# A change to a kernel

A Trainium2 kernel in raw Bass. Each change is traced through the code before it is run; then its result is given, and at the end why.

## The inputs

From the reference program:

~~~python
kernel_name = 'mk_dlrm_tower_d1_rec_r8_039e06'
~~~

The reference program's inputs, by name, type and shape:

~~~text
dense_ctx: float32 [512, 16]
ids: int32 [512, 32]
tbl_0: float32 [125000, 64]
tbl_1: float32 [1000, 64]
tbl_2: float32 [1250, 64]
tbl_3: float32 [125000, 64]
tbl_4: float32 [12500, 64]
tbl_5: float32 [1000, 64]
tbl_6: float32 [1000, 64]
tbl_7: float32 [1250, 64]
tbl_8: float32 [12500, 64]
tbl_9: float32 [1250, 64]
tbl_10: float32 [1250, 64]
tbl_11: float32 [125000, 64]
tbl_12: float32 [1250, 64]
tbl_13: float32 [1250, 64]
tbl_14: float32 [1000, 64]
tbl_15: float32 [1250, 64]
tbl_16: float32 [12500, 64]
tbl_17: float32 [1000, 64]
tbl_18: float32 [1000, 64]
tbl_19: float32 [1250, 64]
tbl_20: float32 [1000, 64]
tbl_21: float32 [12500, 64]
tbl_22: float32 [1250, 64]
tbl_23: float32 [12500, 64]
tbl_24: float32 [12500, 64]
tbl_25: float32 [1250, 64]
tbl_26: float32 [1250, 64]
tbl_27: float32 [1000, 64]
tbl_28: float32 [12500, 64]
tbl_29: float32 [1250, 64]
tbl_30: float32 [1250, 64]
tbl_31: float32 [1000, 64]
W_top1: float32 [272, 512]
b_top1: float32 [512]
W_top2: float32 [512, 256]
b_top2: float32 [256]
W_top3: float32 [256, 1]
L0_rec_W0: float32 [128, 1024]
L0_rec_b0: float32 [128]
L0_rec_W1: float32 [128, 4096]
L0_rec_b1: float32 [128]
~~~

## The kernel

This version passes the check below. Lines that stand in the diff are not repeated here, as marked.

~~~python
from contextlib import ExitStack
import numpy as np
import concourse.bass as bass
from concourse import mybir
B, F, DE, H = 512, 32, 64, 128
P = 128
# ... lines 7 to 47 stand in the diff
    with ExitStack() as ctx:
        def sb(name, shape, dt=f32):
# ... lines 50 to 95 stand in the diff
        b64 = sb("b64", [P, 2])
        bt1s, bt2s, wt3s = sb("bt1s", [P, 4]), sb("bt2s", [P, 2]), sb("wt3s", [P, 2])
        psum = ctx.enter_context(nc.psum_tensor("psum", [P, 8, 512], f32))
        bank = [psum[:, i, :] for i in range(8)]
        ids_in, cross_in, near_in, small_in = sem("ids_in"), sem("cross_in"), sem("near_in"), sem("small_in")
        w1_in = [sem(f"w1_in{i}") for i in range(4)]
        w0z_in, mlp_in = sem("w0z_in"), sem("mlp_in")
        id_zero, id_done = sem("id_zero"), sem("id_done")
        gathered = [sem(f"gathered{i}") for i in range(NQ)]
# ... lines 105 to 136 stand in the diff
            sp.dma_start(idx[:, :, :], ids).then_inc(ids_in, 16)
            sp.dma_start(CROSS, cross_a).then_inc(cross_in, 16)
            sp.dma_start(CROSS_B, cross_b).then_inc(cross_in, 16)
# ... lines 140 to 162 stand in the diff
        @block.gpsimd
        def _(pool):
            pool.memset(ident[:, :], 0.0).then_inc(id_zero, 1)
            pool.wait_ge(id_zero, 1)
            pool.affine_select(out=ident[:, :], in_=ident[:, :], compare_op=ALU.not_equal, fill=1.0, base=0,
                               pattern=[[-1, P]], channel_multiplier=1).then_inc(id_done, 1)
            pool.wait_ge(ids_in, 16)
            for c in range(NC):
                if c >= 2:
                    pool.wait_ge(wrapped, c - 1)
                for f in range(F):
                    if c and f % 8 == 0:
                        pool.wait_ge(gathered[f // 8], 128 * c)
                    if c >= 2 and f % 4 == 0:
                        pool.wait_ge(x_mm, NG * (c - 2) + f // 4 + 1)
                    pool.indirect_dma_start(
                        out=XG[:, c % 2, f, :], out_offset=None, in_=tables[f],
                        in_offset=bass.IndirectOffsetOnAxis(ap=idx[:, c, f:f + 1], axis=0),
                    ).then_inc(gathered[f // 8], 16)
        @block.vector
        def _(dve):
# ... lines 184 to 234 stand in the diff
                v.tensor_copy(in_main(at, [[2 * XW, BP], [NS + F, 2], [1, NS]]),
                              in_main(at + HF, [[2 * XW, BP], [NS, 2], [1, NS]])).then_inc(xt_full, 1)
                dve.wait_ge(xt_full, c + 1)
            def products(c, k):
# ... lines 239 to 267 stand in the diff
                    products(c + 1, 0)
            for k in (1, 3):
                dve.wait_ge(h1_mm, k + 1)
                v.tensor_scalar(H1[:, k, :], bank[k], bt1s[:, k:k + 1], 0.0, ALU.add, ALU.max).then_inc(h1_ev, 1)
            dve.wait_ge(h2_mm, 2)
            v.tensor_scalar(H2[:, 1, :], bank[5], bt2s[:, 1:2], 0.0, ALU.add, ALU.max).then_inc(h2_ev, 1)
        @block.scalar
        def _(act):
# ... lines 276 to 282 stand in the diff
                act.dma_start(dst, src).then_inc(small_in, 16)
            for m in range(F):
                act.wait_ge(v_mm, m + 1)
# ... lines 286 to 296 stand in the diff
                xt = XT[:, c % 2]
                at = NS + 4 * g
                copy(xt[0:64, :, at:at + 4], src[0:64, 0:BP, :])
                n = 4 if g < NG - 1 else 3
                last = copy(xt[64:128, :, at + 1:at + 1 + n], src[64:128, BP:P, 0:n])
# ... lines 302 to 350 stand in the diff
            act.wait_ge(h2_mm, 1)
            a.activation(H2[:, 0, :], bank[4], ACT.Relu, bias=bt2s[:, 0:1]).then_inc(h2_ev, 1)
            act.wait_ge(y_mm, 1)
            copy(Y[:, :], bank[6][0:1, :]).then_inc(y_ev, 1)
        @block.tensor
        def _(pe):
            mm, transpose = nc.tensor.matmul, nc.tensor.transpose
            for n in range(2 * F):
                m = n % F
                if n == 0:
# ... lines 361 to 383 stand in the diff
                if g % 2 and g < 7:
                    pe.wait_ge(gathered[g // 2 + 1], 128 * (c + 1))
                if g == 7:
                    pe.wait_ge(wrapped, c + 1)
                if (use := ("x", c, g)) in pair_before:
                    pe.wait_ge(*pair_out[pair_before[use]])
                for i in range(4):
                    last = transpose(bank[pair_bank[use]][:, i * P:(i + 1) * P],
                                     XG[:, c % 2, 4 * g + i:4 * g + i + 2, :].rearrange("p f d -> p (f d)"), ident[:, :])
                last.then_inc(x_mm, 1)
# ... lines 394 to 479 stand in the diff
                mm(bank[k], WT1[:, 1, cols], ZT[:, 1, :], start=False, stop=False)
                mm(bank[k], WT1C[:, cols], CTX[:, :], start=False, stop=True).then_inc(h1_mm, 1)
            pe.wait_ge(h1_ev, 4)
            for n in range(2):
                for k in range(4):
                    last = mm(bank[4 + n], WT2[:, k, n * P:(n + 1) * P], H1[:, k, :], start=k == 0, stop=k == 3)
                last.then_inc(h2_mm, 1)
            pe.wait_ge(h2_ev, 2)
            for k in range(2):
                last = mm(bank[6][0:1, :], wt3s[:, k:k + 1], H2[:, k, :], start=k == 0, stop=k == 1)
            last.then_inc(y_mm, 1)
def kernel(**inputs):
    import concourse.bacc as bacc
    from concourse.bass_utils import run_bass_kernel_spmd
# ... lines 494 to 509 stand in the diff
        "b0": a["L0_rec_b0"].reshape(H, 1), "b1": a["L0_rec_b1"].reshape(H, 1),
        "ctxt": a["dense_ctx"].T, "wt1": a["W_top1"], "bt1": a["b_top1"].reshape(4, P).T,
        "wt2": a["W_top2"], "bt2": a["b_top2"].reshape(2, P).T, "wt3": a["W_top3"].reshape(2, P).T,
    }
    arrays = {n: np.ascontiguousarray(x) for n, x in arrays.items()}
    nc = bacc.Bacc("TRN2", target_bir_lowering=False, num_devices=1)
    d = {n: nc.dram_tensor(f"in_{n}", x.shape, mybir.dt.from_np(x.dtype), kind="ExternalInput").ap()
         for n, x in arrays.items()}
    out = nc.dram_tensor("out", (B, 1), mybir.dt.float32, kind="ExternalOutput").ap()
    build(nc, d["ids"], [d[f"tbl_{f}"] for f in range(F)], d["near_a"], d["near_b"], d["cross_a"], d["cross_b"],
          d["w1t"], d["w0z"], d["b0"], d["b1"], d["ctxt"], d["wt1"], d["bt1"], d["wt2"], d["bt2"], d["wt3"], out)
    r = run_bass_kernel_spmd(nc, [{f"in_{n}": x for n, x in arrays.items()}], core_ids=[0])
    return r.results[0]["out"]
~~~

## The check

Each version is built for the chip and then run in the instruction-level simulator with its race detector on. The run must end, and the outputs must be finite and agree with the reference within bounds. A version can fail by a data race, a semaphore race, a deadlock, NaN or inf, wrong values, a read of memory that it has not written, or a refusal by the build. The simulator fills memory that was never written with NaN and refuses most reads of bytes that still belong to an earlier tile.

## Change 1, to the kernel above

~~~diff
--- before.py
+++ after.py
@@ -7,41 +7,39 @@
 NC = B // P
 HF = F // 2
 NS = HF // 2
-NN = 2 * (NS * HF + NS)
 NX = HF * HF
-NL = NN + 1
+NBK = 2 * NS
+BW = HF + 4
+NP = NBK * BW
+NQ = 4
+CW = NP // NQ
+TB = HF + 1
+NT = NBK // NQ * TB
+NN = NT + 1
 BP = P // 2
 KB = 4
 NK = BP // KB
-CL = 2 * P
-CX = CL + F
-NP = CX + F
 XW = HF + NS
 PPS = 3
 F1, F2 = 512, 256
 DC = 16
-NQ = 4
 NG = 8
-XK = 7
-NDT = F // 2 + 2
+NDT = (NN + 3) // 4
+DK = 9
 def bank_uses():
-    pair, seven = [("x", 0, g) for g in range(NG)], []
+    uses = [("x", 0, g) for g in range(NG)]
     for c in range(NC):
         for k in range(NK):
-            d = [("d", 0, n) for n in range(3 * k, 3 * k + 3)] if c == 0 and 3 * k < NDT else []
-            pair += d[:1]
-            if k:
-                pair.append(("t", c, k - 1))
-                seven.append(("t2", c, k - 1))
-            pair += d[1:]
-            if c < NC - 1 and XK <= k < XK + NG:
-                pair.append(("x", c + 1, k - XK))
-        pair.append(("t", c, NK - 1))
-        seven.append(("t2", c, NK - 1))
-        if c:
-            seven.append(("z0", c - 1, 0))
-    seven.append(("z0", NC - 1, 0))
-    return pair, {u: n for n, u in enumerate(seven)}
+            if c == 0:
+                uses += [("d", 0, n) for n in coefficient_groups(k)]
+            if c < NC - 1 and k % 2:
+                uses.append(("x", c + 1, k // 2))
+    return uses
+def coefficient_groups(k):
+    if k < DK:
+        return range(0)
+    first = 2 * (k - DK)
+    return range(first, NDT if k == NK - 1 else first + 2)
 def build(nc, ids, tables, near_a, near_b, cross_a, cross_b, w1t, w0z, b0, b1, ctxt, wt1, bt1, wt2, bt2, wt3, out):
     f32, i32 = mybir.dt.float32, mybir.dt.int32
     ALU, ACT = mybir.AluOpType, mybir.ActivationFunctionType
@@ -50,46 +48,38 @@
             return ctx.enter_context(nc.sbuf_tensor(name, shape, dt))
         def sem(name):
             return ctx.enter_context(nc.semaphore(name))
-        xt_n, t_n, t2_n = BP * 2 * XW, 2 * F * P, 2 * F * F
-        T_AT = 2 * xt_n
-        T2_AT = T_AT + 2 * t_n
-        MAIN_N = T2_AT + 2 * t2_n
-        F_AT, W1_AT = T_AT + t_n, T2_AT
-        D_AT = F_AT - F * NL
-        assert F_AT + F * NX <= T2_AT and W1_AT + F * H <= MAIN_N and D_AT >= xt_n
+        xt_n, u_n = BP * 2 * XW, CW * P
+        U_AT = 2 * xt_n
+        D_AT = U_AT + u_n
+        MAIN_N = U_AT + 2 * u_n
         main = sb("main", [P, MAIN_N])
-        XT = main[:, 0:T_AT].rearrange("p (c b m) -> p c b m", c=2, m=2 * XW)
-        T = main[:, T_AT:T2_AT].rearrange("p (c t n b) -> p c t n b", c=2, t=2, b=BP)
-        T2 = main[:, T2_AT:MAIN_N].rearrange("p (c m b) -> p c m b", c=2, b=BP)
-        FX = main[:, F_AT:F_AT + F * NX].rearrange("p (m n) -> p m n", m=F)
-        D = main[:, D_AT:F_AT].rearrange("p (m n) -> p m n", m=F)
-        W1T = main[:, W1_AT:W1_AT + F * H].rearrange("p (m o) -> p m o", m=F)
-        H2 = main[:, 0:2 * B].rearrange("p (k b) -> p k b", k=2)
-        wt = T_AT + t_n
-        WT1 = main[:, wt:wt + 2 * F1].rearrange("p (k n) -> p k n", k=2)
-        WT1C = main[0:DC, wt + 2 * F1:wt + 3 * F1]
-        WT2 = main[:, wt + 3 * F1:wt + 3 * F1 + 4 * F2].rearrange("p (k n) -> p k n", k=4)
+        XT = main[:, 0:U_AT].rearrange("p (c b m) -> p c b m", c=2, m=2 * XW)
+        U = main[:, U_AT:MAIN_N].rearrange("p (c n h b) -> p c n h b", c=2, h=2, b=BP)
+        W1T = main[:, U_AT:U_AT + F * H].rearrange("p (m o) -> p m o", m=F)
+        near_at = U_AT + F * H
+        NEAR, NEAR_B = [main[:, near_at + i * NQ * NN:near_at + (i + 1) * NQ * NN].rearrange("p (q n) -> p q n", q=NQ)
+                        for i in range(2)]
+        cross_at = near_at + 2 * NQ * NN
+        CROSS, CROSS_B = [main[:, cross_at + i * NX:cross_at + (i + 1) * NX] for i in range(2)]
+        assert cross_at + 2 * NX <= D_AT and NN <= CW
+        D = main[:, D_AT:D_AT + NN * P].rearrange("p (n q m) -> p n q m", q=NQ, m=F)
+        coef = sb("coef", [P, NN * H])
+        DT = coef[:, :].rearrange("p (n o) -> p n o", o=H)
+        FX = coef[:, 0:F * NX].rearrange("p (m n) -> p m n", m=F)
         def in_main(at, dims):
             return bass.AP(main[:, 0:1].tensor, at, [[MAIN_N, P]] + dims)
+        def in_fx(at, dims):
+            return bass.AP(coef[:, 0:1].tensor, at, [[NN * H, P]] + dims)
         PP = sb("PP", [P, PPS, KB, NP])
-        U = sb("U", [P, 2, 2 * CL])
-        U2 = sb("U2", [P, 2, 2 * 2 * F])
-        DT = sb("DT", [P, F, 2, H])
-        DLT = sb("DLT", [P, 8, H])
-        GL = sb("GL", [P, 2, 8, BP])
-        GG = sb("GG", [P, 2, 8, BP])
         W0Z = sb("W0Z", [P, 8, H])
         ZT = sb("ZT", [P, 2, B])
         XG = sb("XG", [P, 2, F + 1, DE])
+        WT1, WT1C, WT2 = sb("WT1", [P, 2, F1]), sb("WT1C", [DC, F1]), sb("WT2", [P, 4, F2])
         H1 = XG[:, 0, 0:F, :].rearrange("p f d -> p (f d)").rearrange("p (k b) -> p k b", k=4)
-        DL = GL[:, :, :, :].rearrange("p a m b -> p (a m b)").rearrange("p (m q r) -> p m q r", m=8, q=4)
-        gg = GG[:, :, :, :].rearrange("p a m b -> p (a m b)")
-        NEAR, NEAR_B = gg[:, 0:NN], gg[:, NL:NL + NN]
-        B0_NEAR, NEAR_L = gg[:, NN:NL], gg[:, 0:NL]
-        zt = ZT[:, :, :].rearrange("p z b -> p (z b)")
-        CROSS, CROSS_B = zt[:, 0:NX], zt[:, NX:2 * NX]
+        spent = PP[:, 0:2].rearrange("p s b n -> p (s b n)")
+        H2 = spent[:, 0:2 * B].rearrange("p (k b) -> p k b", k=2)
+        Y = spent[0:1, 2 * B:3 * B]
         CTX = sb("CTX", [DC, B])
-        Y = U[0:1, 0, :]
         ident = sb("ident", [P, P])
         idx = sb("idx", [P, NC, F], i32)
         b0s, b1s = sb("b0s", [P, 1]), sb("b1s", [P, 1])
@@ -105,32 +95,26 @@
         zeroed = sem("zeroed")
         cross_sum, near_sum, b_sum = sem("cross_sum"), sem("near_sum"), sem("b_sum")
         v_mm, v_ev = sem("v_mm"), sem("v_ev")
-        moved, left = sem("moved"), sem("left")
+        moved = sem("moved")
         dt_mm = sem("dt_mm")
         pair_act, pair_dve = sem("pair_act"), sem("pair_dve")
         x_mm = sem("x_mm")
-        b7_ev = sem("b7_ev")
         xt_full, wrapped = sem("xt_full"), sem("wrapped")
-        pp_ready = sem("pp_ready")
+        pp_ready, e_ready = sem("pp_ready"), sem("e_ready")
         t_mm, u_ev = sem("t_mm"), sem("u_ev")
-        tr_mm = sem("tr_mm")
-        g_in = sem("g_in")
-        z1_mm, z1_ev, z0_mm, z0_ev = sem("z1_mm"), sem("z1_ev"), sem("z0_mm"), sem("z0_ev")
+        z_mm, z_ev = sem("z_mm"), sem("z_ev")
         h1_mm, h1_ev, h2_mm, h2_ev = sem("h1_mm"), sem("h1_ev"), sem("h2_mm"), sem("h2_ev")
         y_mm, y_ev, out_done = sem("y_mm"), sem("y_ev"), sem("out_done")
-        pair_uses, use7 = bank_uses()
+        pair_uses = bank_uses()
         pair_bank, pair_out, counts = {}, {}, {pair_act: 0, pair_dve: 0}
         for i, use in enumerate(pair_uses):
-            by = pair_dve if use[0] == "d" and use[2] % 3 != 1 else pair_act
+            by = pair_dve if use[0] == "d" and use[2] % 2 else pair_act
             counts[by] += 1
             pair_bank[use] = 4 + i % 2
             pair_out[use] = by, counts[by]
         pair_before = dict(zip(pair_uses[2:], pair_uses))
         def coefficient_slot(n):
-            if n < F // 2:
-                return DT[:, 2 * n:2 * n + 2, :, :].rearrange("p a b o -> p (a b o)")
-            n -= F // 2
-            return DLT[:, 4 * n:4 * n + 4, :].rearrange("p a o -> p (a o)")
+            return coef[:, 4 * n * H:min(4 * n + 4, NN) * H]
         block = ctx.enter_context(nc.Block())
         @block.sync
         def _(sp):
@@ -140,23 +124,9 @@
             for i in range(4):
                 sp.dma_start(W1T[:, 8 * i:8 * i + 8, :], w1t[:, 8 * i:8 * i + 8, :]).then_inc(w1_in[i], 16)
             sp.dma_start(W0Z[:, :, :], w0z).then_inc(w0z_in, 16)
-            for c in range(NC):
-                sp.wait_ge(b7_ev, use7["t2", c, NK - 1] + 1)
-                if c:
-                    sp.wait_ge(z0_mm, c)
-                else:
-                    sp.wait_ge(dt_mm, NDT)
-                for q in range(4):
-                    for h in range(2):
-                        for dst, r in ((GL, 0), (GG, F)):
-                            sp.dma_start(
-                                dst[32 * q:32 * q + 32, h, :, :],
-                                T2[64 * h + r:64 * h + r + F, c % 2, 8 * q:8 * q + 8, :],
-                            ).then_inc(g_in, 16)
-                if c == NC - 1:
-                    sp.dma_start(WT1, wt1[0:2 * P, :].rearrange("(k p) n -> p k n", p=P)).then_inc(mlp_in, 16)
-                    sp.dma_start(WT1C, wt1[2 * P:, :]).then_inc(mlp_in, 16)
-                    sp.dma_start(WT2, wt2.rearrange("(k p) n -> p k n", p=P)).then_inc(mlp_in, 16)
+            sp.dma_start(WT1[:, :, :], wt1[0:2 * P, :].rearrange("(k p) n -> p k n", p=P)).then_inc(mlp_in, 16)
+            sp.dma_start(WT1C[:, :], wt1[2 * P:, :]).then_inc(mlp_in, 16)
+            sp.dma_start(WT2[:, :, :], wt2.rearrange("(k p) n -> p k n", p=P)).then_inc(mlp_in, 16)
             sp.wait_ge(y_ev, 1)
             sp.dma_start(out.rearrange("b o -> o b"), Y[:, :]).then_inc(out_done, 16)
             sp.wait_ge(out_done, 16)
@@ -184,51 +154,55 @@
             v = nc.vector
             dve.wait_ge(cross_in, 32)
             v.tensor_tensor(CROSS, CROSS, CROSS_B, ALU.add).then_inc(cross_sum, 1)
-            v.memset(PP[:, :, :, CL + 2 * NS:CL + 2 * NS + 1], 1.0).then_inc(zeroed, 1)
-            v.memset(PP[:, :, :, CL + 2 * NS + 1:CX], 0.0).then_inc(zeroed, 1)
-            v.memset(DL[:, :, :, 2 * NS + 1:F], 0.0).then_inc(zeroed, 1)
+            ends = PP[:, :, :, :].rearrange("p s b (n w) -> p (s b) n w", w=BW)
+            v.memset(ends[:, :, 0:1, BW - 1], 1.0).then_inc(zeroed, 1)
+            v.memset(ends[:, :, 1:NBK, BW - 1], 0.0).then_inc(zeroed, 1)
+            v.memset(NEAR[:, 1:NQ, NT:NN], 0.0).then_inc(zeroed, 1)
             dve.wait_ge(near_in, 48)
-            tiles, tiles_b = [x[:, 0:CL].rearrange("p (g n) -> p g n", g=2)[:, :, HF:] for x in (NEAR, NEAR_B)]
-            v.tensor_tensor(tiles, tiles, tiles_b, ALU.add).then_inc(near_sum, 1)
-            v.tensor_tensor(NEAR[:, CL:], NEAR[:, CL:], NEAR_B[:, CL:], ALU.add).then_inc(near_sum, 1)
+            for q, n in ((0, HF), (1, 0)):
+                v.tensor_tensor(NEAR[:, q::2, n:NT], NEAR[:, q::2, n:NT], NEAR_B[:, q::2, n:NT], ALU.add).then_inc(near_sum, 1)
             dve.wait_ge(small_in, 96)
             v.tensor_scalar_mul(b64[:, 0:1], b0s[:, :], float(DE)).then_inc(b_sum, 1)
             v.tensor_scalar_mul(b64[:, 1:2], b1s[:, :], float(DE)).then_inc(b_sum, 1)
             def move(half, second):
                 if half == 0:
-                    m0, col, mm, jj, ss = HF, 0, 1, NX + HF, (NX if second else HF)
-                    base = F_AT
+                    m0, mm, jj, ss = HF, 1, NX + HF, (NX if second else HF)
+                    base = 0
                 else:
-                    m0, col, mm, jj, ss = 0, P, HF, NX + 1, (NX if second else 1)
-                    base = F_AT + HF * NX
+                    m0, mm, jj, ss = 0, HF, NX + 1, (NX if second else 1)
+                    base = HF * NX
                 turn = 1 if half else -1
                 for s in range(1 if second else 0, NS + 1):
                     if s == NS:
-                        parts, at = ((0, NS),), D_AT + m0 * NL + CL + half * NS
+                        parts = (0, 4), (4, NS)
                     else:
                         cut = HF - s if half else s
-                        parts, at = ((0, cut), (cut, HF)), D_AT + m0 * NL + col + s * HF
+                        parts = (0, cut), (cut, HF)
                     for j0, j1 in parts:
                         if j1 == j0:
                             continue
-                        d = in_main(at + j0, [[NL, HF], [1, j1 - j0]])
+                        if s == NS:
+                            q, n, step = 2 * half + j0 // 4, HF, TB
+                        else:
+                            q, n, step = 2 * half + s // 4, s % 4 * TB + j0, 1
+                        d = in_main(D_AT + n * P + q * F + m0, [[1, HF], [step * P, j1 - j0]])
                         other = (j0 + turn * s) % HF
                         off = base + j0 * (jj - ss) + other * ss
-                        last = v.tensor_tensor(d, d, in_main(off, [[mm, HF], [jj, j1 - j0]]), ALU.add)
-                last.then_inc(moved, 1)
+                        last = v.tensor_tensor(d, d, in_fx(off, [[mm, HF], [jj, j1 - j0]]), ALU.add)
+                        if (s, j1) == (NS, NS):
+                            last.then_inc(moved, 1)
+                        yield
+            def moves(half):
+                yield from move(half, False)
+                dve.wait_ge(moved, 3 - 2 * half)
+                yield from move(half, True)
             def wrap_field(c):
                 dve.wait_ge(gathered[0], 128 * (c + 1))
                 v.tensor_copy(XG[:, c % 2, F, :], XG[:, c % 2, 0, :]).then_inc(wrapped, 1)
-            for n, half in enumerate((1, 0)):
-                dve.wait_ge(v_ev, F + HF * (n + 1))
-                move(half, False)
-                dve.wait_ge(moved, 2 * n + 1)
-                move(half, True)
-                if n == 0:
-                    wrap_field(0)
-            dve.wait_ge(moved, 4)
-            v.tensor_copy(DL[:, :, :, 0:2 * NS + 1],
-                          D[:, :, CL:].rearrange("p (q m) r -> p m q r", q=4)).then_inc(left, 1)
+            dve.wait_ge(v_ev, F + HF)
+            for _ in moves(1):
+                pass
+            wrap_field(0)
             def repeat(c):
                 dve.wait_ge(*pair_out["x", c, NG - 1])
                 at = (c % 2) * xt_n
@@ -239,29 +213,32 @@
                 n = NK * c + k
                 if n >= PPS:
                     dve.wait_ge(t_mm, n - PPS + 1)
-                pp = PP[:, n % PPS]
+                pp = PP[:, n % PPS].rearrange("p b (s w) -> p b s w", w=BW)
                 x0 = (c % 2) * xt_n + KB * k * 2 * XW + NS
                 for g in range(2):
                     at = x0 + g * HF
-                    v.tensor_tensor(pp[:, :, g * P:(g + 1) * P].rearrange("p b (s j) -> p b s j", s=NS),
+                    v.tensor_tensor(pp[:, :, g * NS:(g + 1) * NS, 0:HF],
                                     in_main(at, [[2 * XW, KB], [0, NS], [1, HF]]),
                                     in_main(at, [[2 * XW, KB], [2 * g - 1, NS], [1, HF]]), ALU.mult)
-                x = XT[:, c % 2, KB * k:KB * k + KB, NS:NS + F]
-                v.tensor_copy(pp[:, :, CX:NP], x)
-                x = x.rearrange("p b (g m) -> p b g m", g=2)
-                v.tensor_tensor(pp[:, :, CL:CL + 2 * NS].rearrange("p b (g m) -> p b g m", g=2),
+                x = XT[:, c % 2, KB * k:KB * k + KB, NS:NS + F].rearrange("p b (g m) -> p b g m", g=2)
+                v.tensor_tensor(pp[:, :, :, HF].rearrange("p b (g m) -> p b g m", g=2),
                                 x[:, :, :, 0:NS], x[:, :, :, NS:HF], ALU.mult).then_inc(pp_ready, 1)
             repeat(0)
             products(0, 0)
+            rest = moves(0)
+            dve.wait_ge(v_ev, 2 * F)
             for c in range(NC):
                 for k in range(1, NK):
                     products(c, k)
                     if c == 0:
-                        for n in range(3 * k - 3, min(3 * k, NDT)):
+                        for _ in range(4):
+                            next(rest, None)
+                        for n in coefficient_groups(k):
                             if pair_out["d", 0, n][0] is pair_dve:
                                 dve.wait_ge(dt_mm, n + 1)
-                                v.tensor_copy(coefficient_slot(n), bank[pair_bank["d", 0, n]]).then_inc(pair_dve, 1)
-                    if k == XK + NG - 2 and c < NC - 1:
+                                slot = coefficient_slot(n)
+                                v.tensor_copy(slot, bank[pair_bank["d", 0, n]][:, 0:slot.shape[1]]).then_inc(pair_dve, 1)
+                    if k == NK - 2 and c < NC - 1:
                         wrap_field(c + 1)
                 if c < NC - 1:
                     repeat(c + 1)
@@ -276,7 +253,7 @@
             a = nc.scalar
             def copy(dst, src):
                 return a.activation(dst, src, ACT.Copy)
-            for dst, src in ((NEAR, near_a), (NEAR_B, near_b), (B0_NEAR, b0)):
+            for dst, src in ((NEAR[:, :, 0:NT], near_a), (NEAR_B[:, :, 0:NT], near_b), (NEAR[:, 0, NT:NN], b0)):
                 act.dma_start(dst, src).then_inc(near_in, 16)
             for dst, src in ((b0s[:, :], b0), (b1s[:, :], b1), (bt1s[:, :], bt1), (bt2s[:, :], bt2),
                              (wt3s[:, :], wt3), (CTX[:, :], ctxt)):
@@ -286,11 +263,13 @@
                 copy(FX[:, m, :], bank[m % 4][:, 0:NX]).then_inc(v_ev, 1)
             for m in range(F):
                 act.wait_ge(v_mm, F + m + 1)
-                copy(D[:, m, :], bank[m % 4][:, 0:NL]).then_inc(v_ev, 1)
+                copy(D[:, :, :, m].rearrange("p n q -> p q n"),
+                     bank[m % 4][:, 0:NQ * NN].rearrange("p (q n) -> p q n", q=NQ)).then_inc(v_ev, 1)
             def dt_out(n):
                 if pair_out["d", 0, n][0] is pair_act:
                     act.wait_ge(dt_mm, n + 1)
-                    copy(coefficient_slot(n), bank[pair_bank["d", 0, n]]).then_inc(pair_act, 1)
+                    slot = coefficient_slot(n)
+                    copy(slot, bank[pair_bank["d", 0, n]][:, 0:slot.shape[1]]).then_inc(pair_act, 1)
             def x_out(c, g):
                 act.wait_ge(x_mm, NG * c + g + 1)
                 src = bank[pair_bank["x", c, g]].rearrange("p (m b) -> p b m", m=4)
@@ -302,49 +281,47 @@
                 if n == 3:
                     last = copy(xt[64:128, :, NS:NS + 1], src[64:128, BP:P, 3:4])
                 last.then_inc(pair_act, 1)
+            def e_columns(n):
+                c, k = divmod(n, NK)
+                act.wait_ge(*pair_out["x", c, NG - 1])
+                if n >= PPS:
+                    act.wait_ge(t_mm, n - PPS + 1)
+                copy(PP[:, n % PPS].rearrange("p b (s w) -> p b s w", w=BW)[:, :, :, HF + 1:HF + 3],
+                     XT[:, c % 2, KB * k:KB * k + KB, NS:NS + F].rearrange("p b (s w) -> p b s w", w=2)).then_inc(e_ready, 1)
             for g in range(NG):
                 x_out(0, g)
+            e_columns(0)
+            e_columns(1)
             act.wait_ge(b_sum, 2)
-            def moments_out(n):
+            def moments_out(c, k):
+                n = NK * c + k
                 act.wait_ge(t_mm, n + 1)
-                if n >= 2:
-                    act.wait_ge(tr_mm, n - 1)
-                src = psum[:, 2 * (n % 2):2 * (n % 2) + 2, :]
-                copy(U[:, n % 2, :].rearrange("p (q n) -> p q n", q=2), src[:, :, 0:CL])
-                copy(U2[:, n % 2, :].rearrange("p (q n) -> p q n", q=2), src[:, :, CL:NP]).then_inc(u_ev, 1)
-            def transposed_out(c, k):
-                n = NK * c + k
-                act.wait_ge(tr_mm, n + 1)
-                if k == 0 and c == 0:
-                    act.wait_ge(moved, 4)
-                if k == 0 and c >= 2:
-                    act.wait_ge(g_in, 256 * (c - 1))
-                src = bank[pair_bank["t", c, k]].rearrange("p (h t i m) -> p h t m i", h=2, t=2, i=KB)
-                for h in range(2):
-                    last = copy(T[:, (c + 1) % 2, :, F * h:F * h + F, KB * k:KB * k + KB], src[:, h])
-                last.then_inc(pair_act, 1)
-                copy(T2[:, c % 2, :, KB * k:KB * k + KB], bank[7][:, 0:P].rearrange("p (i m) -> p m i", i=KB)).then_inc(b7_ev, 1)
-            def z1_out(c):
-                act.wait_ge(z1_mm, c + 1)
-                a.activation(ZT[:, 1, P * c:P * c + P], bank[6][:, 0:P], ACT.Identity, bias=b64[:, 1:2]).then_inc(z1_ev, 1)
-            def z0_out(c):
-                act.wait_ge(z0_mm, c + 1)
-                a.activation(ZT[:, 0, P * c:P * c + P], bank[7][:, 0:P], ACT.Identity, bias=b64[:, 0:1]).then_inc(b7_ev, 1)
+                if c == 1 and k == 0:
+                    act.wait_ge(dt_mm, NDT)
+                if c >= 2 and k == 0:
+                    act.wait_ge(z_mm, c - 1)
+                copy(U[:, c % 2, :, :, KB * k:KB * k + KB].rearrange("p n h i -> p h n i"),
+                     psum[:, 2 * (n % 2):2 * (n % 2) + 2, 0:KB * CW].rearrange("p h (i n) -> p h n i", i=KB)).then_inc(u_ev, 1)
+            def z_out(c):
+                act.wait_ge(z_mm, c + 1)
+                a.activation(ZT[:, 1, P * c:P * c + P], bank[6][:, 0:P], ACT.Identity, bias=b64[:, 1:2]).then_inc(z_ev, 1)
+                a.activation(ZT[:, 0, P * c:P * c + P], bank[7][:, 0:P], ACT.Identity, bias=b64[:, 0:1]).then_inc(z_ev, 1)
             for c in range(NC):
                 for k in range(NK):
-                    moments_out(NK * c + k)
-                    if k:
-                        transposed_out(c, k - 1)
-                    if c == 0 and 3 * k < NDT:
-                        dt_out(3 * k + 1)
-                    if c < NC - 1 and XK <= k < XK + NG:
-                        x_out(c + 1, k - XK)
-                transposed_out(c, NK - 1)
+                    moments_out(c, k)
+                    if c == 0:
+                        for n in coefficient_groups(k):
+                            dt_out(n)
+                    if c < NC - 1 and k % 2:
+                        x_out(c + 1, k // 2)
+                    if c < NC - 1 and k == NK - 1:
+                        e_columns(NK * c + k + 1)
+                        e_columns(NK * c + k + 2)
+                    elif k < NK - 2:
+                        e_columns(NK * c + k + 2)
                 if c:
-                    z1_out(c - 1)
-                    z0_out(c - 1)
-            z1_out(NC - 1)
-            z0_out(NC - 1)
+                    z_out(c - 1)
+            z_out(NC - 1)
             for k in (0, 2):
                 act.wait_ge(h1_mm, k + 1)
                 a.activation(H1[:, k, :], bank[k], ACT.Relu, bias=bt1s[:, k:k + 1]).then_inc(h1_ev, 1)
@@ -361,23 +338,21 @@
                     pe.wait_ge(cross_sum, 1)
                 if n == F:
                     pe.wait_ge(near_sum, 2)
+                    pe.wait_ge(zeroed, 3)
                 if n < F and m % 8 == 0:
                     pe.wait_ge(w1_in[m // 8], 16)
                 if n >= 4:
                     pe.wait_ge(v_ev, n - 3)
-                cols, pairs = (NX, CROSS) if n < F else (NL, NEAR_L)
+                cols, pairs = (NX, CROSS) if n < F else (NQ * NN, NEAR.rearrange("p q n -> p (q n)"))
                 mm(bank[m % 4][:, 0:cols], W1T[:, m, :], pairs, start=True, stop=True).then_inc(v_mm, 1)
             def coefficients(n):
                 pe.wait_ge(*pair_out[pair_before["d", 0, n]])
+                if n == 0:
+                    pe.wait_ge(moved, 4)
                 to = bank[pair_bank["d", 0, n]]
-                for i in range(4):
-                    src = D[:, 2 * n + i // 2, (i % 2) * P:(i % 2) * P + P] if n < 16 else \
-                        DL[:, 4 * (n - 16) + i, :, :].rearrange("p q r -> p (q r)")
-                    last = transpose(to[:, i * P:(i + 1) * P], src, ident[:, :])
+                for i in range(min(4, NN - 4 * n)):
+                    last = transpose(to[:, i * P:(i + 1) * P], D[:, 4 * n + i].rearrange("p q m -> p (q m)"), ident[:, :])
                 last.then_inc(dt_mm, 1)
-            def bank7(*use):
-                if use7[use]:
-                    pe.wait_ge(b7_ev, use7[use])
             def x_group(c, g):
                 if g == 0:
                     pe.wait_ge(gathered[0], 128 * (c + 1))
@@ -394,86 +369,58 @@
             pe.wait_ge(id_done, 1)
             for g in range(NG):
                 x_group(0, g)
-            pe.wait_ge(left, 1)
-            pe.wait_ge(zeroed, 3)
             def moments(c, k):
                 n = NK * c + k
                 pe.wait_ge(pp_ready, n + 1)
+                pe.wait_ge(e_ready, n + 1)
                 if n == 0:
                     pe.wait_ge(v_ev, 2 * F)
                 if n >= 2:
                     pe.wait_ge(u_ev, n - 1)
                 for i in range(KB):
-                    for h in range(2):
-                        lo = BP * h
-                        last = mm(bank[2 * (n % 2) + h][F * i:F * i + F, 0:NP],
-                                  XT[lo:lo + BP, c % 2, KB * k + i, NS:NS + F], PP[lo:lo + BP, n % PPS, i, :], start=True, stop=True)
+                    for q in range(NQ):
+                        for h in range(2):
+                            lo = BP * h
+                            last = mm(bank[2 * (n % 2) + h][F * q:F * q + F, i * CW:i * CW + CW],
+                                      XT[lo:lo + BP, c % 2, KB * k + i, NS:NS + F],
+                                      PP[lo:lo + BP, n % PPS, i, q * CW:q * CW + CW], start=True, stop=True)
                 last.then_inc(t_mm, 1)
-            def turn(c, k):
-                n = NK * c + k
-                pe.wait_ge(u_ev, n + 1)
-                use = ("t", c, k)
-                pe.wait_ge(*pair_out[pair_before[use]])
-                for i in range(4):
-                    transpose(bank[pair_bank[use]][:, i * P:(i + 1) * P], U[:, n % 2, i * P:(i + 1) * P], ident[:, :])
-                bank7("t2", c, k)
-                transpose(bank[7][:, 0:P], U2[:, n % 2, :], ident[:, :]).then_inc(tr_mm, 1)
             def contract(c):
                 if c:
-                    pe.wait_ge(z1_ev, c)
-                z = bank[6][:, 0:P].rearrange("p (h b) -> p h b", h=2)
-                pe.wait_ge(*pair_out["t", c, NK - 1])
-                for m in range(F):
-                    for t in range(2):
-                        mm(z, DT[:, m, t, :], T[:, (c + 1) % 2, t].rearrange("p (h m) b -> p h m b", h=2)[:, :, m, :],
-                           start=m == 0 and t == 0, stop=False)
-                        yield
-                pe.wait_ge(g_in, 256 * (c + 1))
-                for m in range(8):
-                    last = mm(z, DLT[:, m, :], GL[:, :, m, :], start=False, stop=m == 7)
-                    if m < 7:
-                        yield
-                last.then_inc(z1_mm, 1)
-                yield
-            def gram(c):
-                bank7("z0", c, 0)
+                    pe.wait_ge(z_ev, 2 * c)
+                z1, z0 = bank[6][:, 0:P], bank[7][:, 0:P]
+                pe.wait_ge(u_ev, NK * (c + 1))
                 if c == 0:
                     pe.wait_ge(w0z_in, 16)
-                z = bank[7][:, 0:P].rearrange("p (h b) -> p h b", h=2)
-                for m in range(8):
-                    last = mm(z, W0Z[:, m, :], GG[:, :, m, :], start=m == 0, stop=m == 7)
-                last.then_inc(z0_mm, 1)
+                for n in range(8):
+                    mm(z0, W0Z[:, n, :], U[:, c % 2, n // 2 * BW + TB + n % 2].rearrange("p h b -> p (h b)"),
+                       start=n == 0, stop=n == 7)
+                    yield
+                for n in range(NN):
+                    if c == 0 and n % 4 == 0:
+                        pe.wait_ge(*pair_out["d", 0, n // 4])
+                    at = n // TB * BW + n % TB if n < NT else BW - 1
+                    last = mm(z1, DT[:, n, :], U[:, c % 2, at].rearrange("p h b -> p (h b)"), start=n == 0, stop=n == NN - 1)
+                    if n == NN - 1:
+                        last.then_inc(z_mm, 1)
+                    yield
             for c in range(NC):
                 last_chunk = contract(c - 1) if c else iter(())
                 for k in range(NK):
                     moments(c, k)
-                    next(last_chunk, None)
-                    next(last_chunk, None)
-                    mine = range(3 * k, 3 * k + 3) if c == 0 and 3 * k < NDT else ()
-                    for n in mine[:1]:
-                        coefficients(n)
-                    if k:
-                        turn(c, k - 1)
-                    for n in mine[1:]:
-                        coefficients(n)
-                    next(last_chunk, None)
-                    next(last_chunk, None)
-                    if c < NC - 1 and XK <= k < XK + NG:
-                        x_group(c + 1, k - XK)
-                next(last_chunk, None)
-                next(last_chunk, None)
-                next(last_chunk, None)
-                turn(c, NK - 1)
+                    for _ in range(4):
+                        next(last_chunk, None)
+                    if c == 0:
+                        for n in coefficient_groups(k):
+                            coefficients(n)
+                    if c < NC - 1 and k % 2:
+                        x_group(c + 1, k // 2)
                 for _ in last_chunk:
                     pass
-                if c:
-                    gram(c - 1)
             for _ in contract(NC - 1):
                 pass
-            gram(NC - 1)
             pe.wait_ge(mlp_in, 48)
-            pe.wait_ge(z1_ev, NC)
-            pe.wait_ge(b7_ev, use7["z0", NC - 1, 0] + 1)
+            pe.wait_ge(z_ev, 2 * NC)
             for k in range(4):
                 cols = slice(k * P, (k + 1) * P)
                 mm(bank[k], WT1[:, 0, cols], ZT[:, 0, :], start=True, stop=False)
@@ -494,16 +441,17 @@
     a = {n: np.asarray(x) for n, x in inputs.items()}
     w0 = a["L0_rec_W0"].reshape(H, F, F)
     i, j = [], []
-    for shifts in (range(NS), range(NS, NS + 1)):
-        for g in range(2):
-            for s in shifts:
-                for n in range(HF if s < NS else NS):
-                    i.append(HF * g + n)
-                    j.append(HF * g + (n + (s if g else -s)) % HF)
+    for q in range(NQ):
+        g = q // 2
+        for block in range(4):
+            s = 4 * (q % 2) + block
+            for n, shift in [(n, s) for n in range(HF)] + [(s, NS)]:
+                i.append(HF * g + n)
+                j.append(HF * g + (n + (shift if g else -shift)) % HF)
     arrays = {
         "ids": a["ids"].reshape(NC, P, F).transpose(1, 0, 2),
         **{f"tbl_{f}": a[f"tbl_{f}"] for f in range(F)},
-        "near_a": w0[:, i, j], "near_b": w0[:, j, i],
+        "near_a": w0[:, i, j].reshape(H, NQ, NT), "near_b": w0[:, j, i].reshape(H, NQ, NT),
         "cross_a": w0[:, :HF, HF:].reshape(H, NX), "cross_b": w0[:, HF:, :HF].transpose(0, 2, 1).reshape(H, NX),
         "w1t": a["L0_rec_W1"].reshape(H, F, H).transpose(2, 1, 0),
         "w0z": w0.reshape(H, F, 4, 8).transpose(2, 1, 3, 0).reshape(P, 8, H),
~~~

### Trace

1. Hunks in order.
 - Constants: NBK=16, BW=20, NP=320, CW=80, TB=17, NT=68, NN=69, NDT=18, DK=9. `bank_uses` now covers only "x" and "d" on banks 4/5.
 - Buffers: `U` moves into `main`. W1T/NEAR/CROSS lie in U slot 0 and D in slot 1. `coef` holds FX, then DT. WT1/WT1C/WT2 become own tensors, and H2/Y lie in PP slots 0-1.
 - Semaphores: `left`, `b7_ev`, `tr_mm`, `g_in`, `z0_*`, `z1_*` go; `e_ready`, `z_mm`, `z_ev` come.
 - SP: the T2 gather DMAs go and the weight DMAs come early.
 - DVE: new memsets, near adds, `move` as a generator spread over k, new product layout.
 - ACT: D copy, `e_columns`, `moments_out` into U, `z_out`.
 - PE: column-split `moments`, one `contract`, transposes removed.
 - Host: index order for `near_a`/`near_b`.

2. Space. `main` = 6144+2·10240 = 26624 floats = 106496 B; coef 35328; PP 15360; XG 16896; W0Z and ZT 4096 each; WT1/WT1C/WT2 10240; CTX 2048; ident and idx 1024; the rest about 50. The total is near 195.6 KB, against about 208 KiB usable. The assert: cross_at = 10240+552 = 10792, and 10792+512 = 11304 ≤ 16384. D needs 8832 ≤ 10240 floats. All fit.

3. Host order against D. Each q has 4 blocks of 16 shifted pairs plus the pair (s, NS), 17 columns, s = 4(q%2)+block; 4·68 = 272 entries fit `reshape(H, NQ, NT)`. Are diagonals doubled? Shift 0 is block 0 of even q, columns 0..15; the add for q=0 starts at n=HF=16, and for odd q at 0. Column 68 holds b0 in q=0 by DMA and zero in q=1..3 by memset, so all of NEAR is written. PE at n==F waits `near_sum` 2 (behind `near_in` 48) and `zeroed` 3. Coverage is complete.

4. Does `move` address the new D? For s<8: q=2·half+s//4, n=s%4·17+j0, address D_AT+n·128+q·32+m0, column step 128. For s=8: j0=0 gives q=2·half, j0=4 gives the next q, n=16, step 17·128, hence columns 16, 33, 50, 67. This is the host position of pair (j, NS). `in_fx` uses row size 8832, which is coef's. With j0=4, other = 12 for either turn, and j=4..7 do not wrap. The values land where they should.

5. Generator counts. The first pass over half 0 emits 1+14+2 = 17 operations and the second 16, so 33. Four per k from k=1 give 32 by k=8, and the 33rd at k=9. `moved` goes 1, 2 for half 1 and 3, 4 for half 0; the self-waits are 3-2·half = 1 and 3, which separates the two read-modify-write passes over the same D, as a same-engine read after write needs. Within one pass the columns are disjoint. Half 1 starts at `v_ev` 48, when m 0..15 exist; half 0 follows `dve.wait_ge(v_ev, 2 * F)`. While half 1 adds, ACT writes D at m≥16: interleaved, but different words.

6. Is FX overwritten early? `coefficients(0)` on PE waits `moved` 4, and slot writes follow `dt_mm`. At k=9 DVE issues products(0,9), which needs t_mm 7, then the 33rd add, then waits dt_mm 2 for n=1. PE reaches coefficients(0) after moments(0,9), which needs pp_ready 10 and e_ready 10, both issued earlier. No cycle.

7. Pair banks. The list starts x(0,0..7), x(1,0..3) at k=1,3,5,7, then d0 at index 12 (bank 4, ACT), d1 at 13 (bank 5, DVE), x(1,4) at 14 after d0. PE, ACT and DVE each emit groups before x, in list order, so the counts agree. At k=15 the range is 12..17; n=17 transposes one block and its slot has 128 columns. x(1,7) then needs `wrapped` 2, issued by DVE at k=14. This closes.

8. PP layout. Products fill columns 0..15 of each block, the NS pairs column 16, `e_columns` 17-18, memsets column 19 (1.0 in block 0 only). All 320 are written before moments, which waits `pp_ready` and `e_ready`. On ACT, e(0), e(1) precede the loop; iteration k issues n+2 up to k=13; k=15 issues the next chunk's first two after x_out(c+1,7). For n=7 the reuse wait is t_mm 5, which is moments(0,4) in the same slot 7%3=1. For c=3 the last is e(63) at k=13. Nothing is missed.

9. Moments. Out is partitions 32q..32q+31, columns i·80..i·80+79, at most 320 of 512. Could row tiles collide? The PSUM page of the Trainium skill forbids different row tiles in one bank at once, while column tiles may share one. Here h selects both row half and bank (`2 * (n % 2) + h`), so each bank sees one row tile. Every matmul starts its own group; a later start clears bits, not data, and nothing accumulates. Reuse waits `u_ev` n-1.

10. U slot hazards. Slot 0 at c=0 overwrites W1T, NEAR, CROSS: ACT has waited `v_mm` 64 by then, and PE had waited DVE's sums. Slot 1 at c=1 overwrites D: `act.wait_ge(dt_mm, NDT)`. For c=2, `z_mm` 1 means contract(0) is done. The copy has three free dimensions on each side, with matching shapes.

11. Contract. z0 reads block n//2, column 17+n%2: field 8q+n, matching w0z's (q f),n order. z1 reads n//17·20+n%17, and column 19 for n=68, where only q=0 has a nonzero coefficient and a one. Banks 7 and 6 each hold one group. contract(c) waits `u_ev` 16(c+1) and `z_ev` 2c; d slots are waited at n%4==0. There are 77 steps: 64 inside the chunk, the rest after it, then ACT's z_out(c-1). PE needs nothing from ACT in between that follows z_out. No deadlock.

12. Tail. SP's removed waits guarded gathers and aliasing that are gone; `mlp_in` 48 remains. H2 and Y overwrite PP after h2_mm, which follows all moments and hence both writers of PP. `z_ev` 8 frees banks 0-3 and 6. XT slot reuse: x_out(c+1) follows ACT's wait for t_mm of chunk c-1's last moments, itself behind the DVE reads. The XG wrap column is rewritten by DVE after it waited the older x(…,7) output.

13. Operand legality. Both SBUF inputs of the DVE adds start at partition 0; PSUM reads are by ACT and DVE only, PSUM writes by PE only. The stepped slice `q::2` yields an ordinary stride.

14. Weighing. No fault was found. The riskiest new access is U slot 1 over D, closed by `act.wait_ge(dt_mm, NDT)`; next is DT over FX, closed by `pe.wait_ge(moved, 4)`. Remaining doubt lies in the many index remaps. The forecast is that the version should pass.

Verdict before the run: it passes the check (chance of passing: 87 in 100).

### Result

The version passed the check. It also gave the right result on a Trainium2 chip.

## Why change 1 passed

A near version failed with a data race:

~~~text
RaceCondition: Single-core race (core 0)
READ(main) without proper synchronization with prior op WRITE(main) which is Activation instruction #86, but this READ is only synchronized with Activation instructions through #85.
Prior Instruction I-1026 : ACT Activation wait:S[x_mm]>=7 out=[dt.float32@main_set+32:[[26624, 64], [48, 64], [1, 4]]] in=[dt.float32@psum_set+2048:[[4096, 64], [1, 64], [128, 4]], 0, 1, 0] func=ActivationFunctionType.Copy 
Current Instruction I-1032 : ACT Activation out=[dt.float32@PP_set+17:[[3840, 128], [20, 64], [1, 2]]] in=[dt.float32@main_set+8:[[26624, 128], [48, 4], [1, 32]], 0, 1, 0] func=ActivationFunctionType.Copy  update:S[e_ready]++1
~~~

From that version to this one:

~~~diff
--- before.py
+++ after.py
@@ -284,4 +284,5 @@
             def e_columns(n):
                 c, k = divmod(n, NK)
+                act.wait_ge(*pair_out["x", c, NG - 1])
                 if n >= PPS:
                     act.wait_ge(t_mm, n - PPS + 1)
@@ -304,7 +305,6 @@
             def z_out(c):
                 act.wait_ge(z_mm, c + 1)
-                cols = slice(c % 2 * P, c % 2 * P + P)
-                a.activation(ZT[:, 1, P * c:P * c + P], bank[6][:, cols], ACT.Identity, bias=b64[:, 1:2]).then_inc(z_ev, 1)
-                a.activation(ZT[:, 0, P * c:P * c + P], bank[7][:, cols], ACT.Identity, bias=b64[:, 0:1]).then_inc(z_ev, 1)
+                a.activation(ZT[:, 1, P * c:P * c + P], bank[6][:, 0:P], ACT.Identity, bias=b64[:, 1:2]).then_inc(z_ev, 1)
+                a.activation(ZT[:, 0, P * c:P * c + P], bank[7][:, 0:P], ACT.Identity, bias=b64[:, 0:1]).then_inc(z_ev, 1)
             for c in range(NC):
                 for k in range(NK):
@@ -320,7 +320,6 @@
                     elif k < NK - 2:
                         e_columns(NK * c + k + 2)
-                    if c >= 2 and k == 0:
-                        z_out(c - 2)
-            z_out(NC - 2)
+                if c:
+                    z_out(c - 1)
             z_out(NC - 1)
             for k in (0, 2):
@@ -388,8 +387,7 @@
                 last.then_inc(t_mm, 1)
             def contract(c):
-                if c >= 2:
-                    pe.wait_ge(z_ev, 2 * (c - 1))
-                cols = slice(c % 2 * P, c % 2 * P + P)
-                z1, z0 = bank[6][:, cols], bank[7][:, cols]
+                if c:
+                    pe.wait_ge(z_ev, 2 * c)
+                z1, z0 = bank[6][:, 0:P], bank[7][:, 0:P]
                 pe.wait_ge(u_ev, NK * (c + 1))
                 if c == 0:
~~~

The easiest place to break is `e_columns`, a new ACT copy of `XT` columns that ACT's own `x_out` has just written. `act.wait_ge(*pair_out["x", c, NG - 1])` keeps it right; for c=0 it is `pair_act` at 8, posted by the last copy of group 7.

The near version lacks that line. Its message names the pair: the write at `main_set+32` waits on `x_mm` 7, so it is group 6 (at = 8+24), and the read of 32 columns from `main_set+8` feeds `PP_set+17`, `e_columns(0)`. Activation #85 fits the code: 9 DMAs, 64 copies, 12 copies for groups 0 to 5. ACT's wait for `x_mm` 8 implies group 5 through PE's `pair_before` wait, and nothing later.

The deciding rule comes from the message: issue order on ACT does not order a read after a write. The Trainium skill's VectorE page agrees, measuring a stale same-engine read, ScalarE's accumulator output included.

The near diff also stops sharing banks 6 and 7 by halves: `pe.wait_ge(z_ev, 2 * c)` now puts each contraction behind ACT's read. Whether the halved form would collide was not run alone.

The trace in hindsight. The forecast was right. The recount agrees: 195584 bytes plus small tensors, 33 adds, d0 at index 12, 77 contraction steps, `cross_at` 10792.

The weakness is an omission. Step 8 checks that PP is fully written and when its slots are reused, but never asks what orders `e_columns`' read of `XT` after ACT's own `x_out`, nor quotes the wait on `pair_out`. Step 14 then calls U slot 1 over D the riskiest access, while the near run broke at the unexamined read. Step 11 does cite the `z_ev` 2c wait that replaced the halved banks. The pass settles step 14's doubt about the index remaps, on the chip as well.

To carry over. When a change adds an instruction that reads what the same engine wrote a few instructions earlier, look for a wait on the writer's completion, or an explicit drain, and check that it covers the last writer; queue order does not close it.
